# A change to a kernel

A Trainium2 kernel in raw Bass for eight cores. Each change is traced through the code before it is run; then its result is given, and at the end why.

## The inputs

From the reference program:

~~~python
kernel_name = 'mk_seq_postln_d1_jaxref_1024_450b25'
~~~

The reference program's inputs, by name, type and shape, before any split over the cores:

~~~text
L0_attn_input_tensor: float32 [8, 4096, 1024]
L0_attn_ln_gamma: float32 [1024]
L0_attn_ln_beta: float32 [1024]
L0_attn_W_in: float32 [1024, 4232]
L0_attn_b_in: float32 [4232]
L0_attn_A_log: float32 [8]
L0_attn_D_skip: float32 [8]
L0_attn_dt_bias: float32 [8]
L0_attn_W_out: float32 [2048, 1024]
L0_attn_b_out: float32 [1024]
L0_ffn_U1: float32 [1024, 256]
L0_ffn_V1: float32 [256, 4096]
L0_ffn_b1: float32 [4096]
L0_ffn_U2: float32 [4096, 256]
L0_ffn_V2: float32 [256, 1024]
L0_ffn_b2: float32 [1024]
~~~

## The kernel

This version passes the check below. Parts that the changes do not touch are left out, as marked.

~~~python
import numpy as np
from contextlib import ExitStack
import concourse.bass as bass
import concourse.mybir as mybir
from concourse.bass import AP
from concourse.bass_utils import run_bass_kernel_spmd
F32 = mybir.dt.float32
I32 = mybir.dt.int32
AF = mybir.ActivationFunctionType
ALU = mybir.AluOpType
D = 1024
SEQ = 4096
HEADS = 8
T = 512
NT = SEQ // T
NC = 4
EPS = 1e-5
RING = 6
WZ, WX, WO, WU2, WU1, WV1, WV2, WP = 0, 16, 32, 48, 56, 58, 66, 68
TZ, TX, TO = WZ, WX, WO
TP = 48
PAIR = {1: 4, 2: 5, 3: 3, 4: 0, 5: 1, 6: 6, 7: 2}
RAW = {1: 0, 2: 2, 6: 3}
COMB = {4: 0, 5: 1, 7: 2, 3: 3}
def build_nc():
    nc = bass.Bass("TRN2", target_bir_lowering=False)
    ctx = ExitStack()
    def din(name, shape):
        return nc.dram_tensor(name, shape, F32, kind="ExternalInput")
    dx = din("x", [SEQ, D])
    dxf = din("xf", [8, 128, SEQ])
    dw = din("wst", [84, 128, 1024])
# ... lines 33 to 50 left out
    dout = nc.dram_tensor("out", [SEQ, D], F32, kind="ExternalOutput")
    dscr = nc.dram_tensor("scr", [2, 8, T], F32, kind="Internal")
    dwt = nc.dram_tensor("wt", [64, 128, 1024], F32, kind="Internal")
    def sb(name, *shape):
        return ctx.enter_context(nc.sbuf_tensor(name, list(shape), F32))
# ... lines 56 to 59 left out
    xs = [sb("xs0", 128, NC, 512), sb("xs1", 128, NC, 512)]
    M = [sb("M0", 128, 2, 2, 384), sb("M1", 128, 2, 2, 384)]
    W = sb("W", 128, 2, 384)
    abc = sb("abc", 128, 2, T)
    S = sb("S", 128, 4608)
    MV = [sb("MV0", 128, T), sb("MV1", 128, T)]
# ... lines 66 to 68 left out
    ring = sb("ring", 128, RING, 1024)
    wbc = sb("wbcS", 128, 8, 128)
    wdt = sb("wdtS", 128, 8, 8)
    PT = sb("PT", 128, 2, T)
    Hs = sb("Hs", 128, 4, T)
# ... lines 74 to 85 left out
    b1 = sb("b1S", 128, 32)
# ... lines 87 to 105 left out
    hp = [S[:, 3072 + i * 768:3072 + (i + 1) * 768].rearrange("p (a b) -> p a b", a=3) for i in range(2)]
    tw = [S[:, i * 2048:(i + 1) * 2048].rearrange("p (a b) -> p a b", a=4) for i in range(2)]
    tw += [uT[1][:, i * 4:(i + 1) * 4, :] for i in range(2)]
    Wf = xst[1]
    Rb, Mb = xst[0][:, 0:512], xst[0][:, 512:1024]
    QT = PT
    PS = ctx.enter_context(nc.psum_tensor("PS", [128, 4096], F32))
    def ps(bank, n=512, off=0, p0=0, pn=128):
        return PS[p0:p0 + pn, bank * 512 + off:bank * 512 + off + n]
    def sem(name):
        return ctx.enter_context(nc.semaphore(name))
    pe_lnb, pe_dt, pe_bc, pe_z, pe_atm, pe_btm, pe_g = (
        sem(n) for n in ("pe_lnb", "pe_dt", "pe_bc", "pe_z", "pe_atm", "pe_btm", "pe_g"))
    pe_t, pe_p, pe_h, pe_q, pe_f, pe_xs, pe_y, pe_hinc, pe_o = (
        sem(n) for n in ("pe_t", "pe_p", "pe_h", "pe_q", "pe_f", "pe_xs", "pe_y", "pe_hinc", "pe_o"))
    pe_zp, pe_xp, pe_op, pe_xw = (sem(n) for n in ("pe_zp", "pe_xp", "pe_op", "pe_xw"))
    v_u = sem("v_u")
    v_pro, v_st, v_dg, v_na, v_bc, v_a, v_stk, v_gb = (
        sem(n) for n in ("v_pro", "v_st", "v_dg", "v_na", "v_bc", "v_a", "v_stk", "v_gb"))
    v_x1T, v_e, v_mv, v_m, v_qt, v_xs, v_f, v_out, v_g, v_h, v_o, v_x1 = (
        sem(n) for n in ("v_x1T", "v_e", "v_mv", "v_m", "v_qt", "v_xs", "v_f", "v_out", "v_g", "v_h",
                         "v_o", "v_x1"))
    v_zc, v_xp, v_op, v_s3, v_sy, v_su, v_hp = (
        sem(n) for n in ("v_zc", "v_xp", "v_op", "v_s3", "v_sy", "v_su", "v_hp"))
    s_pro, s_l, s_w, s_z, s_e, s_mv, s_p, s_gelu, s_rm, s_uT, s_zc = (
        sem(n) for n in ("s_pro", "s_l", "s_w", "s_z", "s_e", "s_mv", "s_p", "s_gelu", "s_rm", "s_uT", "s_zc"))
    g_bw, g_b2, g_tw = (sem(n) for n in ("g_bw", "g_b2", "g_tw"))
    d_res, d_out, d_scr, d_r, d_xf, d_abc = (
        sem(n) for n in ("d_res", "d_out", "d_scr", "d_r", "d_xf", "d_abc"))
    d_xst = [sem("d_xst%d" % i) for i in range(2)]
    d_tl, d_ts = ([sem("%s%d" % (n, i)) for i in range(4)] for n in ("d_tl", "d_ts"))
    d_w = [sem("d_w%d" % i) for i in range(RING)]
    d_late, d_xf0 = sem("d_late"), sem("d_xf0")
    d_row = [sem("d_row%d" % i) for i in range(NC)]
    n_res, n_late = 12, 6
    d_ts_all = [16 * (6 + 4)] * 4
    def zbase(j, q):
        return 28 * (j - 1) + 7 * q
    def xbase(j, g):
        return 14 * (j - 1) + 7 * g
    def z_weights(j, q, ns):
        return [((dw, WZ + 4 * q + RAW[n]) if n in RAW else (dwt, TZ + 4 * q + COMB[n]), pe_zp, zbase(j, q) + n)
                for n in ns]
    def o_weights(j, q, ns):
        return [((dw, WO + 4 * q + RAW[n]) if n in RAW else (dwt, TO + 4 * q + COMB[n]), pe_op, zbase(j, q) + n)
                for n in ns]
    def x_weights(j, g, ns):
        out = []
        for n in ns:
            for h in range(2):
                if n in RAW:
                    place = (dw, WX + 8 * g + 4 * h + RAW[n])
                else:
                    place = (dwt, TX + 8 * g + 4 * h + COMB[n])
                out.append((place, pe_xp, xbase(j, g) + n))
        return out
    first, rest = (1, 2, 3, 4), (5, 6, 7)
    stream = []
# ... lines 164 to 172 left out
    for j in range(1, NT + 1):
        if j < NT:
            stream += z_weights(j, 0, first + rest)
        stream += [((dw, WU1 + i), pe_p, 2 * j) for i in range(2)]
        for p in range(16):
            if p % 2 == 0:
                stream += [((dw, WV1 + p // 2), pe_h, 32 * (j - 1) + 2 * p + 4)]
            if p:
                stream += [((None, p - 1), pe_q, 16 * (j - 1) + p)]
        stream += [((None, 15), pe_q, 16 * j)]
        if j < NT:
            stream += x_weights(j, 0, (1,))
        stream += [((dw, WV2 + i), pe_f, 4 * j) for i in range(2)]
# ... lines 186 to 188 left out
            stream += x_weights(j, 1, first + rest) + o_weights(j, 1, first + rest)
            stream += z_weights(j, 3, first + rest)
            stream += o_weights(j, 2, first + rest) + o_weights(j, 3, first + rest)
    landings, landed = [0] * RING, []
    for n, ((tensor, _), _, _) in enumerate(stream):
        landings[n % RING] += 16 if tensor else 32
        landed.append(landings[n % RING])
    def sync_program(e):
        for dst, src in (
            (ident[:], dident.ap()), (ones[:], dones.ap()), (gam[:], dgam.ap()), (bet[:], dbet.ap()),
            (wdt[:], dwdt.ap()), (wbc[:], dwbc.ap()), (bdt[:], dbdt.ap()), (dtb[:], ddtb.ap()),
            (Acol[:], dalog.ap()), (bBs[:], dbB.ap()), (bCs[64:128], dbC.ap()), (bz[:], dbz.ap()),
        ):
            e.dma_start(out=dst, in_=src).then_inc(d_res, 16)
        for n, ((tensor, place), _, _) in enumerate(stream):
            if n == n_first:
                for i in range(4):
                    e.wait_ge(d_ts[i], d_ts_all[i])
            if n == RING:
                for dst, src in (
                    (mask[:], dmask.ap()), (Dbc[:], AP(ddsk, 0, [[0, 128], [1, 8]])),
                    (bxb[:], AP(dbx, 0, [[0, 128], [1, 2048]])), (bob[:], AP(dbo, 0, [[0, 128], [1, 1024]])),
                    (b2b[:], AP(db2, 0, [[0, 128], [1, 1024]])), (b1[:], db1.ap()),
                ):
                    e.dma_start(out=dst, in_=src).then_inc(d_late, 16)
            if n >= RING:
                _, done, count = stream[n - RING]
                e.wait_ge(done, count)
            if tensor is None:
                e.dma_start(out=ring[:, n % RING, 0:512],
                            in_=AP(dwt, (TP + place) * 131072, [[1024, 128], [1, 512]])).then_inc(d_w[n % RING], 16)
                e.dma_start(out=ring[:, n % RING, 512:896],
                            in_=AP(dw, (WP + place) * 131072, [[1024, 128], [1, 384]])).then_inc(d_w[n % RING], 16)
                continue
            e.dma_start(out=ring[:, n % RING], in_=AP(tensor, place * 131072, [[1024, 128], [1, 1024]])).then_inc(
                d_w[n % RING], 16)
        e.wait_ge(d_out, 16 * NC * NT)
    def tensor_program(e):
        taken = 0
        def slot():
            nonlocal taken
            n = taken
            taken += 1
            e.wait_ge(d_w[n % RING], landed[n])
            return ring[:, n % RING]
        def ln_broadcast(j):
# ... lines 235 to 273 left out
        def operand(n, a, combined, k, half):
            if n in (1, 2):
                return a[:, k + half * (n - 1), 0:256]
            if n in (5, 7):
                return a[:, k + (half if n == 7 else 0), 256:512]
            return combined[{4: 0, 3: 1, 6: 2}[n]][:, k, :]
# ... lines 280 to 364 left out
        def ffn(j):
# ... lines 366 to 379 left out
            for mt in range(2):
# ... lines 381 to 383 left out
                    mm = e.matmul(ps(4 + mt), w[k // 4][:, o:o + 128], x1T[:, k, :], start=(k == 0), stop=(k == 7))
                mm.then_inc(pe_p, 1)
            e.wait_ge(s_p, 2 * j + 2)
            w1, w2 = {}, {}
            def hidden(m):
                if m % 4 == 0:
                    w1[m // 4] = slot()
                if m >= 4:
                    e.wait_ge(s_gelu, 32 * j + m - 3)
                for k in range(2):
                    o = (m % 4) * 256 + k * 128
                    mm = e.matmul(ps(m % 4), w1[m // 4][:, o:o + 128], PT[:, k, :], start=(k == 0), stop=(k == 1))
                mm.then_inc(pe_h, 1)
            def second(p):
                w = slot()
                e.wait_ge(v_hp, 16 * j + p + 1)
                for n in (1, 2, 7, 3, 4, 5, 6):
                    o = PAIR[n] * 128
                    mm = e.matmul(ps(4 + (n - 1) // 2, 256, (n - 1) % 2 * 256), w[:, o:o + 128],
                                  operand(n, Hs[:, 2 * (p % 2):2 * (p % 2) + 2], hp[p % 2], 0, 1)
                                  if n in (1, 2, 5, 7) else hp[p % 2][:, {4: 0, 3: 1, 6: 2}[n], :],
                                  start=(p == 0 and n in (1, 3, 5, 7)), stop=(p == 15), skip_group_check=True)
                mm.then_inc(pe_q, 1)
            hidden(0)
            hidden(1)
            for p in range(1, 16):
                hidden(2 * p)
                hidden(2 * p + 1)
                second(p - 1)
            second(15)
        def ffn_out(j):
            w = [slot(), slot()]
            e.wait_ge(v_qt, j + 1)
            for c in range(NC):
                if c >= 2:
                    e.wait_ge(v_f, 4 * j + c - 1)
                for n2 in range(2):
                    for k2 in range(2):
                        mm = e.matmul(ps(4 + 2 * (c % 2) + n2), QT[:, k2, c * 128:(c + 1) * 128],
                                      w[k2][:, n2 * 512:(n2 + 1) * 512], start=(k2 == 0), stop=(k2 == 1))
                mm.then_inc(pe_f, 1)
# ... lines 425 to 569 left out
    def vector_program(e):
# ... lines 571 to 586 left out
        def ln_rows(c, done):
            e.drain()
            for i in range(2):
                for h in range(2):
                    e.bn_stats(bst[:, c + i, h, :], r[:, c + i, h * 512:(h + 1) * 512])
            e.drain()
            for i in range(2):
                e.bn_aggr(mv[:, c + i, :], bst[:, c + i, :, :].rearrange("p a b -> p (a b)"))
            rsqrt(slice(c, c + 2))
            for i in range(c, c + 2):
                e.tensor_scalar(r[:, i, :], r[:, i, :], mv[:, i, 0:1], rs[:, i:i + 1],
                                ALU.subtract, ALU.mult).then_inc(done, 1)
        def row_stats(j, c):
            if j:
                e.wait_ge(d_xst[c % 2], 16 * (2 * (j - 1) + c // 2 + 1))
                rows = xst[c % 2][:]
            else:
                e.wait_ge(d_row[c], 16)
                rows = r[:, c, :]
            for i in range(2):
                st = e.bn_stats(bst[:, c, i, :], rows[:, i * 512:(i + 1) * 512])
            if j:
                st.then_inc(v_st, 1)
        def row_scales(j):
            e.drain()
            for c in range(NC):
                e.bn_aggr(mv[:, c, :], bst[:, c, :, :].rearrange("p a b -> p (a b)"))
            rsqrt(slice(0, NC))
            e.scalar_tensor_tensor(nm[:], mv[:, :, 0], -1.0, rs[:], ALU.mult, ALU.mult)
            e.drain()
        def row_diagonals(j):
            if j == 0:
                e.wait_ge(d_res, 16 * n_res)
            e.drain()
            for c in range(NC):
                e.tensor_scalar_mul(Wf[:, c * 128:(c + 1) * 128], ident[:], rs[:, c:c + 1])
            for c in range(NC):
                dg = e.tensor_scalar_mul(Wf[:, 512 + c * 128:512 + (c + 1) * 128], ident[:], nm[:, c:c + 1])
            dg.then_inc(v_dg, 1)
        def ln1(j):
            for c in range(NC):
                row_stats(j, c)
            row_scales(j)
            row_diagonals(j)
# ... lines 631 to 662 left out
        def columns(j):
            if j == 0:
                e.wait_ge(d_late, 16 * n_late)
            e.wait_ge(pe_btm, j + 1)
            if j:
                e.wait_ge(g_bw, 4 * j)
            e.tensor_copy(Btm[:], ps(4, 256).rearrange("p (a b) -> p a b", a=NC))
            e.wait_ge(pe_g, j + 1)
            e.tensor_tensor(Gm[:, 0, :], ps(7, 384), mask[:], ALU.mult)
            e.tensor_tensor(Gm[:, 1, :], ps(5, 384), mask[:], ALU.mult)
            e.wait_ge(pe_atm, j + 1)
            e.tensor_copy(atm[:], ps(6, 384).rearrange("p (a b) -> p a b", a=NC))
            e.drain().then_inc(v_gb, 1)
        def differences(j, q):
            n = 4 * j + q
            m = M[q % 2]
            e.wait_ge(d_abc, 16 * (n + 1))
            if n >= 2:
                e.wait_ge(pe_y, 2 * n - 2)
            for b in range(2):
                for hh in range(2):
                    h, t0 = 2 * q + hh, b * 256
                    e.tensor_scalar(m[:, b, hh, 0:256], abc[:, hh, t0:t0 + 256],
                                    atm[:, 2 * b, 32 + h:33 + h], 0.0, ALU.subtract, ALU.min)
                    dif = e.tensor_scalar(m[:, b, hh, 256:384], abc[:, hh, t0 + 128:t0 + 256],
                                          atm[:, 2 * b + 1, 32 + h:33 + h], 0.0, ALU.subtract, ALU.min)
            dif.then_inc(v_e, 1)
        def masks(j, q, b):
            n = 4 * j + q
            m = M[q % 2]
            e.drain()
            for hh in range(2):
                h = 2 * q + hh
                e.tensor_scalar_mul(W[:, hh, 0:256], Gm[:, b, 0:256], atm[:, 2 * b, h:h + 1])
                e.tensor_scalar_mul(W[:, hh, 256:384], Gm[:, b, 256:384], atm[:, 2 * b + 1, h:h + 1])
            e.drain()
            if b == 0:
                e.wait_ge(s_e, n + 1)
            e.tensor_tensor(m[:, b], m[:, b], W[:], ALU.mult)
            e.drain()
            for hh in range(2):
                h = 2 * q + hh
                for o in (0, 256):
                    dd = e.scalar_tensor_tensor(m[:, b, hh, o:o + 128], ident[:], Dbc[:, h:h + 1],
                                                m[:, b, hh, o:o + 128], ALU.mult, ALU.add)
            dd.then_inc(v_m, 1)
        def carries(j, q):
            e.wait_ge(s_mv, 4 * j + q + 1)
            e.tensor_copy(el[q % 2][:], MV[q % 2][:, 255:512:256])
            e.drain()
            e.tensor_tensor(MV[q % 2][:], MV[q % 2][:], C2[:], ALU.mult).then_inc(v_mv, 1)
        def all_masks(j, q):
            differences(j, q)
            carries(j, q)
            masks(j, q, 0)
            masks(j, q, 1)
# ... lines 719 to 743 left out
        def x_sum(j, g, n):
            e.wait_ge(pe_xp, xbase(j, g) + n)
            bank = 0 if n in (1, 3, 5, 7) else 2
            p = PS[:, bank * 512:(bank + 2) * 512].rearrange("p (a b) -> p a b", a=2)
            fh, c = {1: (0, 0), 2: (0, 0), 3: (1, 0), 4: (1, 2), 5: (1, 2), 6: (1, 0), 7: (0, 2)}[n]
            dst = xs[fh][:, c:c + 2, :]
            if n in (1, 3, 4, 7):
                bias = bxb[:, (2 * g + fh) * 512:(2 * g + fh + 1) * 512]
                for i in range(2):
                    ev = e.tensor_tensor(dst[:, i, :], p[:, i, :], bias, ALU.add)
            else:
                e.drain()
                ev = e.tensor_tensor(dst, p, dst, ALU.add)
            ev.then_inc(v_xp, 1)
# ... lines 758 to 779 left out
        def scaled(j, i):
            u = uT[j % 2][:, 2 * i:2 * i + 2, :]
            e.tensor_tensor(u, u, Rb.unsqueeze(1).broadcast_to([128, 2, 512]), ALU.mult)
            e.drain()
            e.tensor_tensor(u, u, Mb.unsqueeze(1).broadcast_to([128, 2, 512]), ALU.add).then_inc(v_u, 1)
# ... lines 785 to 806 left out
        def o_out(j, q, c):
            e.wait_ge(pe_o, 16 * j + 4 * q + c + 1)
            e.tensor_tensor(r[:, c, :], PS[:, 2 * (c % 2) * 512:2 * (c % 2) * 512 + 1024], r[:, c, :],
                            ALU.add).then_inc(v_o, 1)
        def ffn_sum(j, c):
            e.wait_ge(pe_f, 4 * j + c + 1)
            e.wait_ge(g_b2, 4 * j + c + 1)
            b0 = 2048 + 1024 * (c % 2)
            e.drain()
            e.tensor_tensor(r[:, c, :], PS[:, b0:b0 + 1024], r[:, c, :], ALU.add).then_inc(v_f, 1)
        def x1_copies(j):
            for f in range(8):
                e.wait_ge(pe_t, 8 * j + f + 1)
                e.tensor_copy(uT[j % 2][:, f, :], ps(f % 4)).then_inc(v_x1T, 1)
        def hidden_parts(j, p):
            h, o = Hs[:, 2 * (p % 2):2 * (p % 2) + 2], hp[p % 2]
            a11, a12, a21, a22 = h[:, 0, 0:256], h[:, 1, 0:256], h[:, 0, 256:512], h[:, 1, 256:512]
            e.wait_ge(s_gelu, 32 * j + 2 * p + 2)
            if 16 * j + p >= 2:
                e.wait_ge(pe_q, 16 * j + p - 1)
            e.tensor_tensor(o[:, 0], a21, a22, ALU.add)
            e.drain()
            e.tensor_tensor(o[:, 1], o[:, 0], a11, ALU.subtract)
            e.tensor_tensor(a21, a11, a21, ALU.subtract)
            e.drain()
            e.tensor_tensor(o[:, 2], a12, o[:, 1], ALU.subtract).then_inc(v_hp, 1)
        def q_copies(j):
            e.wait_ge(pe_q, 16 * (j + 1))
            def p(n):
                return ps(4 + (n - 1) // 2, 256, (n - 1) % 2 * 256)
            q11, q12, q21, q22 = QT[:, 0, 0:256], QT[:, 1, 0:256], QT[:, 0, 256:512], QT[:, 1, 256:512]
            e.tensor_copy(q11, p(1))
            e.drain()
            e.tensor_tensor(q12, p(3), q11, ALU.add)
            e.drain()
            e.tensor_tensor(q22, p(5), q12, ALU.add)
            e.tensor_tensor(q11, p(2), q11, ALU.add)
            e.drain()
            e.tensor_tensor(q21, p(7), q22, ALU.add)
            e.tensor_tensor(q12, p(4), q12, ALU.add)
            e.drain()
            e.tensor_tensor(q22, p(4), q22, ALU.add)
            e.tensor_tensor(q12, p(6), q12, ALU.add)
            e.drain().then_inc(v_qt, 1)
# ... lines 851 to 918 left out
        for j in range(1, NT):
# ... lines 920 to 923 left out
            columns(j)
            x1_copies(j - 1)
            differences(j, 0)
            hidden_parts(j - 1, 0)
            carries(j, 0)
            hidden_parts(j - 1, 1)
            masks(j, 0, 0)
            hidden_parts(j - 1, 2)
            masks(j, 0, 1)
            hidden_parts(j - 1, 3)
            differences(j, 1)
            for i in range(4):
                hidden_parts(j - 1, 4 + i)
                if j + 1 < NT:
                    row_stats(j + 1, i)
            hidden_parts(j - 1, 8)
            if j + 1 < NT:
                row_scales(j + 1)
            hidden_parts(j - 1, 9)
            if j + 1 < NT:
                row_diagonals(j + 1)
            for p in range(10, 16):
                hidden_parts(j - 1, p)
            q_copies(j - 1)
            x_sum(j, 0, 1)
            ffn_sum(j - 1, 0)
# ... lines 950 to 1027 left out
        j = NT - 1
        ln_rows(2, v_x1)
        x1_copies(j)
        for p in range(16):
            hidden_parts(j, p)
        q_copies(j)
        ffn_sum(j, 0)
        ffn_sum(j, 1)
# ... lines 1036 to 1039 left out
    def scalar_program(e):
        def ln_copies(j):
            e.wait_ge(pe_lnb, j + 1)
            e.activation(Rb, ps(6), AF.Identity)
            e.activation(Mb, ps(7), AF.Identity).then_inc(s_rm, 1)
        def affine(j):
            for f in range(8):
                e.wait_ge(v_u, 4 * j + f // 2 + 1)
                e.activation(uT[j % 2][:, f, :], uT[j % 2][:, f, :], AF.Identity, scale=gam[:, f:f + 1],
                             bias=bet[:, f:f + 1]).then_inc(s_uT, 1)
        def silu(q):
            for i in range(4):
                ft = 4 * q + i
                e.wait_ge(pe_z, ft + 1)
                e.activation(sz[q % 2][:, i, :], ps(i % 2), AF.Silu, bias=bz[:, ft:ft + 1]).then_inc(s_z, 1)
# ... lines 1055 to 1080 left out
        def softplus(j):
            e.wait_ge(v_na, j + 1)
            e.activation(dtl, dtn, AF.Exp)
            e.drain()
            e.activation(dtl, dtl, AF.Ln, bias=ones[64:72, 0:1]).then_inc(s_l, 1)
        def step_weights(j):
            e.wait_ge(v_a, j + 1)
            for b in range(2):
                bs = slice(b * 256, (b + 1) * 256)
                wx = e.activation(wT[:, bs], aT[:, bs], AF.Exp, scale=-1.0, bias=aT[:, b * 256 + 255:b * 256 + 256])
            wx.then_inc(s_w, 1)
        def hidden(j):
            for mt in range(2):
                e.wait_ge(pe_p, 2 * j + mt + 1)
                e.activation(PT[:, mt, :], ps(4 + mt), AF.Identity).then_inc(s_p, 1)
            for m in range(32):
                n = 32 * j + m
                e.wait_ge(pe_h, n + 1)
                if n >= 4:
                    e.wait_ge(pe_q, n // 2 - 1)
                e.activation(Hs[:, m % 4], ps(m % 4), AF.Gelu_apprx_tanh, bias=b1[:, m:m + 1]).then_inc(s_gelu, 1)
        e.dma_start(out=uT[0][:], in_=AP(dxf, 0, [[SEQ, 128], [128 * SEQ, 8], [1, T]])).then_inc(d_xf0, 16)
        e.wait_ge(d_res, 16 * n_res)
        e.activation(Acol[:], Acol[:], AF.Exp).then_inc(s_pro, 1)
        ln_copies(0)
        affine(0)
# ... lines 1107 to 1144 left out
    def gpsimd_program(e):
# ... lines 1146 to 1155 left out
        def load_features(j):
            if j >= 2:
                e.wait_ge(pe_p, 2 * (j - 1))
            else:
                for i in range(2, 4):
                    e.wait_ge(d_ts[i], d_ts_all[i])
            e.dma_start(out=uT[j % 2][:], in_=AP(dxf, j * T, [[SEQ, 128], [128 * SEQ, 8], [1, T]])).then_inc(d_xf, 16)
# ... lines 1163 to 1169 left out
        def weighted_b(j, q):
            n = 4 * j + q
            if q == 0:
                e.wait_ge(v_gb, j + 1)
            if n >= 2:
                e.wait_ge(pe_hinc, 2 * n - 2)
            for c in range(NC):
                for hh in range(2):
                    h = 64 + 2 * q + hh
                    bw = e.tensor_scalar(Bw[q % 2][:, c, hh, :], Btm[:, c, :], atm[:, c, h:h + 1], None, ALU.mult)
            bw.then_inc(g_bw, 1)
        def parts(i):
            place = 4 * (i // 2) * 131072 + i % 2 * 512
            raw = AP(dw, place, [[1024, 128], [131072, 4], [1, 512]])
            if i < 24:
                return raw, [AP(dwt, place, [[1024, 128], [131072, 4], [1, 512]])]
            return raw, [AP(dwt, (TP + 4 * (i - 24)) * 131072 + c * 128, [[1024, 128], [131072, 4], [1, 128]])
                         for c in range(4)]
        def load_part(i):
            if i >= 4:
                e.wait_ge(d_ts[i % 4], 16 * (i // 4))
            e.dma_start(out=tw[i % 4], in_=parts(i)[0]).then_inc(d_tl[i % 4], 16)
        def combine(i):
            t = tw[i % 4]
            if i + 2 < 28:
                load_part(i + 2)
            e.wait_ge(d_tl[i % 4], 16 * (i // 4 + 1))
            e.tensor_tensor(t[:, 0], t[:, 1], t[:, 0], ALU.subtract)
            e.tensor_tensor(t[:, 1], t[:, 3], t[:, 1], ALU.subtract).then_inc(g_tw, 1)
            e.wait_ge(g_tw, 3 * i + 1)
            e.tensor_tensor(t[:, 3], t[:, 3], t[:, 0], ALU.subtract).then_inc(g_tw, 1)
            e.wait_ge(g_tw, 3 * i + 2)
            e.tensor_tensor(t[:, 2], t[:, 2], t[:, 3], ALU.subtract).then_inc(g_tw, 1)
            e.wait_ge(g_tw, 3 * i + 3)
            stores = parts(i)[1]
            for c, out in enumerate(stores):
                src = t if len(stores) == 1 else t[:, c].rearrange("p (a b) -> p a b", a=4)
                e.dma_start(out=out, in_=src).then_inc(d_ts[i % 4], 16)
        def spread_first(j):
            e.wait_ge(v_a, j + 1)
            e.dma_start(out=dscr.ap()[j % 2], in_=aT[:]).then_inc(d_scr, 16)
            e.wait_ge(d_scr, 16 * (j + 1))
            spread(j, 0)
        def store(j):
            for c in range(NC):
                e.wait_ge(v_out, 4 * j + c + 1)
                e.dma_start(out=AP(dout, (j * T + c * 128) * D, [[D, 128], [1, D]]), in_=r[:, c, :]).then_inc(d_out, 16)
        def load_residual(j):
            e.wait_ge(d_out, 16 * NC * j)
            e.dma_start(out=r[:], in_=AP(dx, j * T * D, [[D, 128], [128 * D, NC], [1, D]])).then_inc(d_r, 16)
        def add_b2(j):
            e.wait_ge(pe_t, 8 * (j + 1))
            for c in range(NC):
                e.tensor_tensor(r[:, c, :], r[:, c, :], b2b[:], ALU.add).then_inc(g_b2, 1)
# ... lines 1224 to 1243 left out
            combine(i)
        load_features(1)
        weighted_b(0, 3)
        for j in range(1, NT):
            spread_first(j)
            weighted_b(j, 0)
            spread(j, 1)
# ... lines 1251 to 1272 left out
def _prep_shared(L0_attn_W_in, L0_attn_b_in, L0_attn_A_log, L0_attn_D_skip,
# ... lines 1274 to 1280 left out
    wz = W[:, 0:2048].reshape(2, 4, 128, 4, 2, 256).transpose(3, 0, 4, 2, 1, 5).reshape(16, 128, 1024)
    wx = W[:, 2048:4096].reshape(2, 2, 2, 128, 2, 2, 512).transpose(4, 1, 0, 5, 3, 2, 6).reshape(16, 128, 1024)
    wo = f(L0_attn_W_out).reshape(4, 2, 2, 128, 2, 512).transpose(0, 1, 4, 3, 2, 5).reshape(16, 128, 1024)
    u1 = f(L0_ffn_U1).reshape(2, 4, 128, 256).transpose(0, 2, 1, 3).reshape(2, 128, 1024)
    v1 = f(L0_ffn_V1).reshape(2, 128, 8, 4, 128).transpose(2, 1, 3, 0, 4).reshape(8, 128, 1024)
    u2 = f(L0_ffn_U2).reshape(2, 8, 2, 128, 2, 128).transpose(0, 2, 4, 3, 1, 5).reshape(8, 128, 1024)
    up = f(L0_ffn_U2).reshape(16, 2, 128, 2, 128)
    wp = np.zeros((16, 128, 1024), np.float32)
    for i, (kh, fh) in enumerate(((0, 0), (1, 0), (1, 1))):
        wp[:, :, i * 128:(i + 1) * 128] = up[:, kh, :, fh, :]
    v2 = f(L0_ffn_V2).reshape(2, 128, 1024)
    m["wst"] = c(np.concatenate([wz, wx, wo, u2, u1, v1, v2, wp], axis=0))
    m["wbc"] = c(W[:, 4096:4224].reshape(8, 128, 128).transpose(1, 0, 2))
    m["wdt"] = c(W[:, 4224:4232].reshape(8, 128, 8).transpose(1, 0, 2))
    m["bz"] = c(b[0:2048].reshape(16, 128).T)
# ... lines 1296 to 1333 left out
~~~

## The check

Each version is built for the chip and then run in the instruction-level simulator with its race detector on. The run must end, and the outputs must be finite and agree with the reference within bounds. A version can fail by a data race, a semaphore race, a deadlock, NaN or inf, wrong values, a read of memory that it has not written, or a refusal by the build. The simulator fills memory that was never written with NaN and refuses most reads of bytes that still belong to an earlier tile.

## Change 1, to the kernel above

~~~diff
--- before.py
+++ after.py
@@ -16,10 +16,14 @@
 NC = 4
 EPS = 1e-5
 RING = 6
-WZ, WX, WO, WU2, WU1, WV1, WV2, WP = 0, 16, 32, 48, 56, 58, 66, 68
+WZ, WX, WO, WU2, WV1, WU1, WV2, WP, WH = 0, 16, 32, 48, 56, 64, 66, 68, 76
 TZ, TX, TO = WZ, WX, WO
-TP = 48
-PAIR = {1: 4, 2: 5, 3: 3, 4: 0, 5: 1, 6: 6, 7: 2}
+TP, TH = 48, 56
+H_ORDER = ((1, 4, 3), (2, 5, 6, 7))
+H_AT = {1: 0, 4: 256, 3: 512, 2: 0, 6: 256, 5: 512, 7: 768}
+U_ORDER = ((1, 2, 7), (3, 4, 5, 6))
+U_AT = {1: 0, 2: 256, 7: 512, 6: 0, 4: 256, 5: 512, 3: 768}
+H_FIRST = (3, 1, 0, 2)
 RAW = {1: 0, 2: 2, 6: 3}
 COMB = {4: 0, 5: 1, 7: 2, 3: 3}
 def build_nc():
@@ -109,6 +113,8 @@
     Wf = xst[1]
     Rb, Mb = xst[0][:, 0:512], xst[0][:, 512:1024]
     QT = PT
+    hb = [Hs, xs[0]]
+    sp = [xs[1][:, 0, 0:256], xs[1][:, 0, 256:512], xs[1][:, 1, 0:256], xs[1][:, 1, 256:512]]
     PS = ctx.enter_context(nc.psum_tensor("PS", [128, 4096], F32))
     def ps(bank, n=512, off=0, p0=0, pn=128):
         return PS[p0:p0 + pn, bank * 512 + off:bank * 512 + off + n]
@@ -118,17 +124,18 @@
         sem(n) for n in ("pe_lnb", "pe_dt", "pe_bc", "pe_z", "pe_atm", "pe_btm", "pe_g"))
     pe_t, pe_p, pe_h, pe_q, pe_f, pe_xs, pe_y, pe_hinc, pe_o = (
         sem(n) for n in ("pe_t", "pe_p", "pe_h", "pe_q", "pe_f", "pe_xs", "pe_y", "pe_hinc", "pe_o"))
-    pe_zp, pe_xp, pe_op, pe_xw = (sem(n) for n in ("pe_zp", "pe_xp", "pe_op", "pe_xw"))
+    pe_zp, pe_xp, pe_op, pe_xw, pe_hp = (sem(n) for n in ("pe_zp", "pe_xp", "pe_op", "pe_xw", "pe_hp"))
     v_u = sem("v_u")
     v_pro, v_st, v_dg, v_na, v_bc, v_a, v_stk, v_gb = (
         sem(n) for n in ("v_pro", "v_st", "v_dg", "v_na", "v_bc", "v_a", "v_stk", "v_gb"))
     v_x1T, v_e, v_mv, v_m, v_qt, v_xs, v_f, v_out, v_g, v_h, v_o, v_x1 = (
         sem(n) for n in ("v_x1T", "v_e", "v_mv", "v_m", "v_qt", "v_xs", "v_f", "v_out", "v_g", "v_h",
                          "v_o", "v_x1"))
-    v_zc, v_xp, v_op, v_s3, v_sy, v_su, v_hp = (
-        sem(n) for n in ("v_zc", "v_xp", "v_op", "v_s3", "v_sy", "v_su", "v_hp"))
-    s_pro, s_l, s_w, s_z, s_e, s_mv, s_p, s_gelu, s_rm, s_uT, s_zc = (
-        sem(n) for n in ("s_pro", "s_l", "s_w", "s_z", "s_e", "s_mv", "s_p", "s_gelu", "s_rm", "s_uT", "s_zc"))
+    v_zc, v_xp, v_op, v_s3, v_sy, v_su, v_hp, v_hc, v_sp = (
+        sem(n) for n in ("v_zc", "v_xp", "v_op", "v_s3", "v_sy", "v_su", "v_hp", "v_hc", "v_sp"))
+    s_pro, s_l, s_w, s_z, s_e, s_mv, s_p, s_gelu, s_rm, s_uT, s_zc, s_hc = (
+        sem(n) for n in ("s_pro", "s_l", "s_w", "s_z", "s_e", "s_mv", "s_p", "s_gelu", "s_rm", "s_uT", "s_zc",
+                         "s_hc"))
     g_bw, g_b2, g_tw = (sem(n) for n in ("g_bw", "g_b2", "g_tw"))
     d_res, d_out, d_scr, d_r, d_xf, d_abc = (
         sem(n) for n in ("d_res", "d_out", "d_scr", "d_r", "d_xf", "d_abc"))
@@ -138,11 +145,19 @@
     d_late, d_xf0 = sem("d_late"), sem("d_xf0")
     d_row = [sem("d_row%d" % i) for i in range(NC)]
     n_res, n_late = 12, 6
-    d_ts_all = [16 * (6 + 4)] * 4
+    part_buffer = [i % 4 if i < 28 else i % 2 for i in range(32)]
+    stores_of = [1 if i < 24 else 2 for i in range(32)]
+    loads_to = [16 * part_buffer[:i + 1].count(part_buffer[i]) for i in range(32)]
+    stores_before = [16 * sum(stores_of[k] for k in range(i) if part_buffer[k] == part_buffer[i]) for i in range(32)]
+    d_ts_all = [16 * sum(stores_of[k] for k in range(32) if part_buffer[k] == b) for b in range(4)]
     def zbase(j, q):
         return 28 * (j - 1) + 7 * q
     def xbase(j, g):
         return 14 * (j - 1) + 7 * g
+    def hbase(j, d):
+        return 49 * j + 7 * (d - 1)
+    def hsums(j, d):
+        return 21 * j + 3 * (d - 1)
     def z_weights(j, q, ns):
         return [((dw, WZ + 4 * q + RAW[n]) if n in RAW else (dwt, TZ + 4 * q + COMB[n]), pe_zp, zbase(j, q) + n)
                 for n in ns]
@@ -174,12 +189,12 @@
         if j < NT:
             stream += z_weights(j, 0, first + rest)
         stream += [((dw, WU1 + i), pe_p, 2 * j) for i in range(2)]
-        for p in range(16):
-            if p % 2 == 0:
-                stream += [((dw, WV1 + p // 2), pe_h, 32 * (j - 1) + 2 * p + 4)]
-            if p:
-                stream += [((None, p - 1), pe_q, 16 * (j - 1) + p)]
-        stream += [((None, 15), pe_q, 16 * j)]
+        stream += [(("first", 0), pe_h, 4 * j)]
+        for d in range(1, 9):
+            for i in range(2):
+                if d < 8:
+                    stream += [(("hidden", (d, i)), pe_hp, hbase(j - 1, d) + (3, 7)[i])]
+                stream += [(("second", (d - 1, i)), pe_q, 16 * (j - 1) + 2 * d - 1 + i)]
         if j < NT:
             stream += x_weights(j, 0, (1,))
         stream += [((dw, WV2 + i), pe_f, 4 * j) for i in range(2)]
@@ -189,9 +204,27 @@
             stream += x_weights(j, 1, first + rest) + o_weights(j, 1, first + rest)
             stream += z_weights(j, 3, first + rest)
             stream += o_weights(j, 2, first + rest) + o_weights(j, 3, first + rest)
+    def pieces(kind, place):
+        def src(tensor, where, column, dims):
+            return AP(tensor, where * 131072 + column, [[1024, 128]] + dims)
+        if kind == "first":
+            return [(0, 4, 256, src(dw, WV1, 0, [[131072, 4], [1, 256]]))]
+        if kind == "hidden":
+            d, i = place
+            if i == 0:
+                return [(0, 1, 256, src(dw, WH + d, 0, [[1, 256]])),
+                        (256, 2, 256, src(dwt, TH + d, 0, [[768, 2], [1, 256]]))]
+            return [(0, 1, 512, src(dw, WH + d, 256, [[1, 512]])), (512, 1, 512, src(dwt, TH + d, 256, [[1, 512]]))]
+        if kind == "second":
+            d, i = place
+            if i == 0:
+                return [(0, 1, 512, src(dw, WP + d, 0, [[1, 512]])), (512, 1, 256, src(dwt, TP + d, 512, [[1, 256]]))]
+            return [(0, 1, 256, src(dw, WP + d, 512, [[1, 256]])), (256, 1, 512, src(dwt, TP + d, 0, [[1, 512]])),
+                    (768, 1, 256, src(dwt, TP + d, 768, [[1, 256]]))]
+        return [(0, 1, 1024, src(kind, place, 0, [[1, 1024]]))]
     landings, landed = [0] * RING, []
-    for n, ((tensor, _), _, _) in enumerate(stream):
-        landings[n % RING] += 16 if tensor else 32
+    for n, ((kind, place), _, _) in enumerate(stream):
+        landings[n % RING] += 16 * len(pieces(kind, place))
         landed.append(landings[n % RING])
     def sync_program(e):
         for dst, src in (
@@ -200,7 +233,7 @@
             (Acol[:], dalog.ap()), (bBs[:], dbB.ap()), (bCs[64:128], dbC.ap()), (bz[:], dbz.ap()),
         ):
             e.dma_start(out=dst, in_=src).then_inc(d_res, 16)
-        for n, ((tensor, place), _, _) in enumerate(stream):
+        for n, ((kind, place), _, _) in enumerate(stream):
             if n == n_first:
                 for i in range(4):
                     e.wait_ge(d_ts[i], d_ts_all[i])
@@ -214,14 +247,11 @@
             if n >= RING:
                 _, done, count = stream[n - RING]
                 e.wait_ge(done, count)
-            if tensor is None:
-                e.dma_start(out=ring[:, n % RING, 0:512],
-                            in_=AP(dwt, (TP + place) * 131072, [[1024, 128], [1, 512]])).then_inc(d_w[n % RING], 16)
-                e.dma_start(out=ring[:, n % RING, 512:896],
-                            in_=AP(dw, (WP + place) * 131072, [[1024, 128], [1, 384]])).then_inc(d_w[n % RING], 16)
-                continue
-            e.dma_start(out=ring[:, n % RING], in_=AP(tensor, place * 131072, [[1024, 128], [1, 1024]])).then_inc(
-                d_w[n % RING], 16)
+            for column, count, width, src in pieces(kind, place):
+                dst = ring[:, n % RING, column:column + count * width]
+                if count > 1:
+                    dst = dst.rearrange("p (a b) -> p a b", a=count)
+                e.dma_start(out=dst, in_=src).then_inc(d_w[n % RING], 16)
         e.wait_ge(d_out, 16 * NC * NT)
     def tensor_program(e):
         taken = 0
@@ -384,33 +414,75 @@
                     mm = e.matmul(ps(4 + mt), w[k // 4][:, o:o + 128], x1T[:, k, :], start=(k == 0), stop=(k == 7))
                 mm.then_inc(pe_p, 1)
             e.wait_ge(s_p, 2 * j + 2)
-            w1, w2 = {}, {}
-            def hidden(m):
-                if m % 4 == 0:
-                    w1[m // 4] = slot()
-                if m >= 4:
-                    e.wait_ge(s_gelu, 32 * j + m - 3)
+            w = slot()
+            for m in range(4):
                 for k in range(2):
-                    o = (m % 4) * 256 + k * 128
-                    mm = e.matmul(ps(m % 4), w1[m // 4][:, o:o + 128], PT[:, k, :], start=(k == 0), stop=(k == 1))
+                    o = (2 * k + m % 2) * 256 + m // 2 * 128
+                    mm = e.matmul(ps(H_FIRST[m]), w[:, o:o + 128], PT[:, k, :], start=(k == 0), stop=(k == 1))
                 mm.then_inc(pe_h, 1)
-            def second(p):
+            inputs = {1: PT[:, 0, 0:256], 2: PT[:, 1, 0:256], 7: PT[:, 1, 256:512], 4: sp[0], 3: sp[1], 6: sp[2],
+                      5: sp[3]}
+            def hidden(d, n, w):
+                a, x2, x = 3 * d % 4, (3 * d + 1) % 4, (3 * d + 2) % 4
+                if n == 1:
+                    if d >= 3:
+                        e.wait_ge(v_hc, hsums(j, d - 2) + 3)
+                    elif d == 2:
+                        e.wait_ge(s_gelu, 16 * j + 2)
+                    else:
+                        e.wait_ge(s_gelu, 16 * j + 1)
+                elif n == 4:
+                    if d >= 2:
+                        e.wait_ge(v_hc, hsums(j, d - 1) + 1)
+                    else:
+                        e.wait_ge(v_sp, j + 1)
+                else:
+                    done, count = {3: (s_hc, hsums(j, d) + 1), 2: (s_gelu, 16 * j + 2 * d), 5: (s_hc, hsums(j, d) + 3),
+                                   6: (s_hc, hsums(j, d) + 2), 7: (v_hc, hsums(j, d) + 2)}[n]
+                    e.wait_ge(done, count)
+                bank = {2: x2, 4: x, 6: x}[n] if n in (2, 4, 6) else a
+                for i in range(2):
+                    o = H_AT[n] + i * 128
+                    mm = e.matmul(ps(bank, 256, i * 256), w[:, o:o + 128], inputs[n],
+                                  start=(n in (1, 2, 4) and i == 0), stop=True, skip_group_check=True)
+                mm.then_inc(pe_hp, 1)
+            def second(d, part, lo, hi, w):
+                order = U_ORDER[part]
+                for x in range(lo, hi):
+                    i, n = x // len(order), order[x % len(order)]
+                    p = 2 * d + i
+                    if part == 0 and x == 0:
+                        e.wait_ge(s_gelu, 16 * j + 2 * d + (1 if d else 2))
+                    elif part == 1 and n == 3:
+                        e.wait_ge(v_hp, 16 * j + p + 1)
+                    h = hb[d % 2][:, 2 * i:2 * i + 2]
+                    o = U_AT[n] + i * 128
+                    mm = e.matmul(ps(4 + (n - 1) // 2, 256, (n - 1) % 2 * 256), w[:, o:o + 128],
+                                  operand(n, h, hp[i], 0, 1) if n in (1, 2, 5, 7)
+                                  else hp[i][:, {4: 0, 3: 1, 6: 2}[n], :],
+                                  start=(p == 0 and n in (1, 3, 5, 7)), stop=(p == 15), skip_group_check=True)
+                if hi == 2 * len(order):
+                    mm.then_inc(pe_q, 1)
+            for d in range(1, 8):
                 w = slot()
-                e.wait_ge(v_hp, 16 * j + p + 1)
-                for n in (1, 2, 7, 3, 4, 5, 6):
-                    o = PAIR[n] * 128
-                    mm = e.matmul(ps(4 + (n - 1) // 2, 256, (n - 1) % 2 * 256), w[:, o:o + 128],
-                                  operand(n, Hs[:, 2 * (p % 2):2 * (p % 2) + 2], hp[p % 2], 0, 1)
-                                  if n in (1, 2, 5, 7) else hp[p % 2][:, {4: 0, 3: 1, 6: 2}[n], :],
-                                  start=(p == 0 and n in (1, 3, 5, 7)), stop=(p == 15), skip_group_check=True)
-                mm.then_inc(pe_q, 1)
-            hidden(0)
-            hidden(1)
-            for p in range(1, 16):
-                hidden(2 * p)
-                hidden(2 * p + 1)
-                second(p - 1)
-            second(15)
+                hidden(d, 1, w)
+                u = slot()
+                second(d - 1, 0, 0, 2, u)
+                hidden(d, 4, w)
+                second(d - 1, 0, 2, 4, u)
+                hidden(d, 3, w)
+                second(d - 1, 0, 4, 6, u)
+                w = slot()
+                hidden(d, 2, w)
+                u = slot()
+                second(d - 1, 1, 0, 2, u)
+                hidden(d, 5, w)
+                second(d - 1, 1, 2, 4, u)
+                hidden(d, 6, w)
+                second(d - 1, 1, 4, 8, u)
+                hidden(d, 7, w)
+            second(7, 0, 0, 6, slot())
+            second(7, 1, 0, 8, slot())
         def ffn_out(j):
             w = [slot(), slot()]
             e.wait_ge(v_qt, j + 1)
@@ -687,14 +759,15 @@
                     dif = e.tensor_scalar(m[:, b, hh, 256:384], abc[:, hh, t0 + 128:t0 + 256],
                                           atm[:, 2 * b + 1, 32 + h:33 + h], 0.0, ALU.subtract, ALU.min)
             dif.then_inc(v_e, 1)
-        def masks(j, q, b):
-            n = 4 * j + q
-            m = M[q % 2]
+        def mask_weights(j, q, b):
             e.drain()
             for hh in range(2):
                 h = 2 * q + hh
                 e.tensor_scalar_mul(W[:, hh, 0:256], Gm[:, b, 0:256], atm[:, 2 * b, h:h + 1])
                 e.tensor_scalar_mul(W[:, hh, 256:384], Gm[:, b, 256:384], atm[:, 2 * b + 1, h:h + 1])
+        def mask_ends(j, q, b):
+            n = 4 * j + q
+            m = M[q % 2]
             e.drain()
             if b == 0:
                 e.wait_ge(s_e, n + 1)
@@ -706,6 +779,9 @@
                     dd = e.scalar_tensor_tensor(m[:, b, hh, o:o + 128], ident[:], Dbc[:, h:h + 1],
                                                 m[:, b, hh, o:o + 128], ALU.mult, ALU.add)
             dd.then_inc(v_m, 1)
+        def masks(j, q, b):
+            mask_weights(j, q, b)
+            mask_ends(j, q, b)
         def carries(j, q):
             e.wait_ge(s_mv, 4 * j + q + 1)
             e.tensor_copy(el[q % 2][:], MV[q % 2][:, 255:512:256])
@@ -818,18 +894,36 @@
             for f in range(8):
                 e.wait_ge(pe_t, 8 * j + f + 1)
                 e.tensor_copy(uT[j % 2][:, f, :], ps(f % 4)).then_inc(v_x1T, 1)
-        def hidden_parts(j, p):
-            h, o = Hs[:, 2 * (p % 2):2 * (p % 2) + 2], hp[p % 2]
-            a11, a12, a21, a22 = h[:, 0, 0:256], h[:, 1, 0:256], h[:, 0, 256:512], h[:, 1, 256:512]
-            e.wait_ge(s_gelu, 32 * j + 2 * p + 2)
-            if 16 * j + p >= 2:
-                e.wait_ge(pe_q, 16 * j + p - 1)
-            e.tensor_tensor(o[:, 0], a21, a22, ALU.add)
-            e.drain()
-            e.tensor_tensor(o[:, 1], o[:, 0], a11, ALU.subtract)
-            e.tensor_tensor(a21, a11, a21, ALU.subtract)
-            e.drain()
-            e.tensor_tensor(o[:, 2], a12, o[:, 1], ALU.subtract).then_inc(v_hp, 1)
+        def input_parts(j):
+            a11, a12, a21, a22 = PT[:, 0, 0:256], PT[:, 1, 0:256], PT[:, 0, 256:512], PT[:, 1, 256:512]
+            e.wait_ge(s_p, 2 * j + 2)
+            e.tensor_tensor(sp[0], a21, a22, ALU.add)
+            e.tensor_tensor(sp[3], a11, a21, ALU.subtract)
+            e.drain()
+            e.tensor_tensor(sp[1], sp[0], a11, ALU.subtract)
+            e.drain()
+            e.tensor_tensor(sp[2], a12, sp[1], ALU.subtract).then_inc(v_sp, 1)
+        def hidden_sums(j, d):
+            h = hb[d % 2].rearrange("p (i f) t -> p f i t", f=2)
+            a, x2, x = 3 * d % 4, (3 * d + 1) % 4, (3 * d + 2) % 4
+            for n, bank, at, put, dst in ((2, x2, 4, 1, h[:, 0, :, 0:256]), (5, a, 5, 2, h[:, 1, :, 256:512]),
+                                          (6, x, 6, 3, h[:, 1, :, 0:256])):
+                e.wait_ge(pe_hp, hbase(j, d) + at)
+                e.wait_ge(s_hc, hsums(j, d) + put)
+                e.tensor_tensor(dst, ps(bank).rearrange("p (a b) -> p a b", a=2), dst, ALU.add).then_inc(v_hc, 1)
+        def hidden_parts(j, d):
+            e.wait_ge(s_gelu, 16 * j + 2 * d + 2)
+            if 8 * j + d:
+                e.wait_ge(pe_q, 16 * j + 2 * d)
+            for i in range(2):
+                h, o = hb[d % 2][:, 2 * i:2 * i + 2], hp[i]
+                a11, a12, a21, a22 = h[:, 0, 0:256], h[:, 1, 0:256], h[:, 0, 256:512], h[:, 1, 256:512]
+                e.tensor_tensor(o[:, 0], a21, a22, ALU.add)
+                e.drain()
+                e.tensor_tensor(o[:, 1], o[:, 0], a11, ALU.subtract)
+                e.tensor_tensor(a21, a11, a21, ALU.subtract)
+                e.drain()
+                e.tensor_tensor(o[:, 2], a12, o[:, 1], ALU.subtract).then_inc(v_hp, 1)
         def q_copies(j):
             e.wait_ge(pe_q, 16 * (j + 1))
             def p(n):
@@ -924,26 +1018,40 @@
             columns(j)
             x1_copies(j - 1)
             differences(j, 0)
+            input_parts(j - 1)
             hidden_parts(j - 1, 0)
             carries(j, 0)
+            hidden_sums(j - 1, 1)
+            mask_weights(j, 0, 0)
             hidden_parts(j - 1, 1)
-            masks(j, 0, 0)
+            mask_ends(j, 0, 0)
+            hidden_sums(j - 1, 2)
+            mask_weights(j, 0, 1)
             hidden_parts(j - 1, 2)
-            masks(j, 0, 1)
+            mask_ends(j, 0, 1)
+            hidden_sums(j - 1, 3)
+            differences(j, 1)
             hidden_parts(j - 1, 3)
-            differences(j, 1)
-            for i in range(4):
-                hidden_parts(j - 1, 4 + i)
-                if j + 1 < NT:
-                    row_stats(j + 1, i)
-            hidden_parts(j - 1, 8)
+            if j + 1 < NT:
+                row_stats(j + 1, 0)
+            hidden_sums(j - 1, 4)
+            if j + 1 < NT:
+                row_stats(j + 1, 1)
+            hidden_parts(j - 1, 4)
+            hidden_sums(j - 1, 5)
+            if j + 1 < NT:
+                row_stats(j + 1, 2)
+            hidden_parts(j - 1, 5)
+            if j + 1 < NT:
+                row_stats(j + 1, 3)
+            hidden_sums(j - 1, 6)
             if j + 1 < NT:
                 row_scales(j + 1)
-            hidden_parts(j - 1, 9)
+            hidden_parts(j - 1, 6)
             if j + 1 < NT:
                 row_diagonals(j + 1)
-            for p in range(10, 16):
-                hidden_parts(j - 1, p)
+            hidden_sums(j - 1, 7)
+            hidden_parts(j - 1, 7)
             q_copies(j - 1)
             x_sum(j, 0, 1)
             ffn_sum(j - 1, 0)
@@ -1028,8 +1136,11 @@
         j = NT - 1
         ln_rows(2, v_x1)
         x1_copies(j)
-        for p in range(16):
-            hidden_parts(j, p)
+        input_parts(j)
+        hidden_parts(j, 0)
+        for d in range(1, 8):
+            hidden_sums(j, d)
+            hidden_parts(j, d)
         q_copies(j)
         ffn_sum(j, 0)
         ffn_sum(j, 1)
@@ -1093,12 +1204,35 @@
             for mt in range(2):
                 e.wait_ge(pe_p, 2 * j + mt + 1)
                 e.activation(PT[:, mt, :], ps(4 + mt), AF.Identity).then_inc(s_p, 1)
-            for m in range(32):
-                n = 32 * j + m
-                e.wait_ge(pe_h, n + 1)
-                if n >= 4:
-                    e.wait_ge(pe_q, n // 2 - 1)
-                e.activation(Hs[:, m % 4], ps(m % 4), AF.Gelu_apprx_tanh, bias=b1[:, m:m + 1]).then_inc(s_gelu, 1)
+            for m in range(4):
+                e.wait_ge(pe_h, 4 * j + m + 1)
+                g = e.activation(Hs[:, m], ps(H_FIRST[m]), AF.Gelu_apprx_tanh, bias=b1[:, m:m + 1])
+                if m >= 2:
+                    g.then_inc(s_gelu, 1)
+            for d in range(1, 8):
+                h = hb[d % 2]
+                quarter = h.rearrange("p (i f) t -> p f i t", f=2)
+                a, x = 3 * d % 4, (3 * d + 2) % 4
+                if d >= 2:
+                    e.wait_ge(pe_q, 16 * j + 2 * d - 2)
+                for i, (bank, dst) in enumerate(((a, quarter[:, 0, :, 0:256]), (x, quarter[:, 1, :, 256:512]),
+                                                 (a, quarter[:, 1, :, 0:256]))):
+                    e.wait_ge(pe_hp, hbase(j, d) + i + 1)
+                    e.activation(dst, ps(bank).rearrange("p (a b) -> p a b", a=2), AF.Identity).then_inc(s_hc, 1)
+                e.wait_ge(v_hc, hsums(j, d) + 1)
+                for i in range(2):
+                    m = 4 * d + 2 * i
+                    e.activation(h[:, 2 * i, 0:256], h[:, 2 * i, 0:256], AF.Gelu_apprx_tanh, bias=b1[:, m:m + 1])
+                e.wait_ge(v_hc, hsums(j, d) + 3)
+                for i in range(2):
+                    m = 4 * d + 2 * i + 1
+                    g = e.activation(h[:, 2 * i + 1], h[:, 2 * i + 1], AF.Gelu_apprx_tanh, bias=b1[:, m:m + 1])
+                g.then_inc(s_gelu, 1)
+                e.wait_ge(pe_hp, hbase(j, d) + 7)
+                for i in range(2):
+                    m = 4 * d + 2 * i
+                    g = e.activation(h[:, 2 * i, 256:512], ps(a, 256, i * 256), AF.Gelu_apprx_tanh, bias=b1[:, m:m + 1])
+                g.then_inc(s_gelu, 1)
         e.dma_start(out=uT[0][:], in_=AP(dxf, 0, [[SEQ, 128], [128 * SEQ, 8], [1, T]])).then_inc(d_xf0, 16)
         e.wait_ge(d_res, 16 * n_res)
         e.activation(Acol[:], Acol[:], AF.Exp).then_inc(s_pro, 1)
@@ -1183,17 +1317,19 @@
             raw = AP(dw, place, [[1024, 128], [131072, 4], [1, 512]])
             if i < 24:
                 return raw, [AP(dwt, place, [[1024, 128], [131072, 4], [1, 512]])]
-            return raw, [AP(dwt, (TP + 4 * (i - 24)) * 131072 + c * 128, [[1024, 128], [131072, 4], [1, 128]])
-                         for c in range(4)]
+            return raw, [AP(dwt, (TP + 2 * (i - 24) + c) * 131072, [[1024, 128], [256, 4], [1, 256]])
+                         for c in range(2)]
         def load_part(i):
-            if i >= 4:
-                e.wait_ge(d_ts[i % 4], 16 * (i // 4))
-            e.dma_start(out=tw[i % 4], in_=parts(i)[0]).then_inc(d_tl[i % 4], 16)
+            b = part_buffer[i]
+            if stores_before[i]:
+                e.wait_ge(d_ts[b], stores_before[i])
+            e.dma_start(out=tw[b], in_=parts(i)[0]).then_inc(d_tl[b], 16)
         def combine(i):
-            t = tw[i % 4]
-            if i + 2 < 28:
+            b = part_buffer[i]
+            t = tw[b]
+            if i + 2 < 30:
                 load_part(i + 2)
-            e.wait_ge(d_tl[i % 4], 16 * (i // 4 + 1))
+            e.wait_ge(d_tl[b], loads_to[i])
             e.tensor_tensor(t[:, 0], t[:, 1], t[:, 0], ALU.subtract)
             e.tensor_tensor(t[:, 1], t[:, 3], t[:, 1], ALU.subtract).then_inc(g_tw, 1)
             e.wait_ge(g_tw, 3 * i + 1)
@@ -1203,8 +1339,10 @@
             e.wait_ge(g_tw, 3 * i + 3)
             stores = parts(i)[1]
             for c, out in enumerate(stores):
-                src = t if len(stores) == 1 else t[:, c].rearrange("p (a b) -> p a b", a=4)
-                e.dma_start(out=out, in_=src).then_inc(d_ts[i % 4], 16)
+                src = t if len(stores) == 1 else t[:, :, c * 256:(c + 1) * 256]
+                e.dma_start(out=out, in_=src).then_inc(d_ts[b], 16)
+            if 30 <= i + 2 < 32:
+                load_part(i + 2)
         def spread_first(j):
             e.wait_ge(v_a, j + 1)
             e.dma_start(out=dscr.ap()[j % 2], in_=aT[:]).then_inc(d_scr, 16)
@@ -1244,6 +1382,8 @@
             combine(i)
         load_features(1)
         weighted_b(0, 3)
+        for i in range(28, 32):
+            combine(i)
         for j in range(1, NT):
             spread_first(j)
             weighted_b(j, 0)
@@ -1282,14 +1422,16 @@
     wx = W[:, 2048:4096].reshape(2, 2, 2, 128, 2, 2, 512).transpose(4, 1, 0, 5, 3, 2, 6).reshape(16, 128, 1024)
     wo = f(L0_attn_W_out).reshape(4, 2, 2, 128, 2, 512).transpose(0, 1, 4, 3, 2, 5).reshape(16, 128, 1024)
     u1 = f(L0_ffn_U1).reshape(2, 4, 128, 256).transpose(0, 2, 1, 3).reshape(2, 128, 1024)
-    v1 = f(L0_ffn_V1).reshape(2, 128, 8, 4, 128).transpose(2, 1, 3, 0, 4).reshape(8, 128, 1024)
+    v1 = f(L0_ffn_V1).reshape(2, 128, 2, 8, 2, 128).transpose(2, 0, 4, 1, 3, 5).reshape(8, 128, 1024)
     u2 = f(L0_ffn_U2).reshape(2, 8, 2, 128, 2, 128).transpose(0, 2, 4, 3, 1, 5).reshape(8, 128, 1024)
-    up = f(L0_ffn_U2).reshape(16, 2, 128, 2, 128)
-    wp = np.zeros((16, 128, 1024), np.float32)
+    up = f(L0_ffn_U2).reshape(8, 2, 2, 128, 2, 128).transpose(2, 4, 0, 3, 1, 5)
+    vp = f(L0_ffn_V1).reshape(2, 128, 8, 2, 2, 128).transpose(0, 4, 2, 1, 3, 5)
+    wp, wh = np.zeros((8, 128, 1024), np.float32), np.zeros((8, 128, 1024), np.float32)
     for i, (kh, fh) in enumerate(((0, 0), (1, 0), (1, 1))):
-        wp[:, :, i * 128:(i + 1) * 128] = up[:, kh, :, fh, :]
+        wp[:, :, i * 256:(i + 1) * 256] = up[kh, fh].reshape(8, 128, 256)
+        wh[:, :, i * 256:(i + 1) * 256] = vp[kh, fh].reshape(8, 128, 256)
     v2 = f(L0_ffn_V2).reshape(2, 128, 1024)
-    m["wst"] = c(np.concatenate([wz, wx, wo, u2, u1, v1, v2, wp], axis=0))
+    m["wst"] = c(np.concatenate([wz, wx, wo, u2, v1, u1, v2, wp, wh], axis=0))
     m["wbc"] = c(W[:, 4096:4224].reshape(8, 128, 128).transpose(1, 0, 2))
     m["wdt"] = c(W[:, 4224:4232].reshape(8, 128, 8).transpose(1, 0, 2))
     m["bz"] = c(b[0:2048].reshape(16, 128).T)
~~~

### Trace

1. The hunks, in order.
 - Constants: V1 moves to places 56–63, U1 to 64, WH is 76; TH is 56. H_AT, U_AT and the order tables are new.
 - Aliases: `hb = [Hs, xs[0]]`; `sp` is four quarters of `xs[1]`.
 - Semaphores pe_hp, v_hc, v_sp, s_hc; part bookkeeping for 32 parts.
 - Stream and `pieces`: one or more DMAs per ring slot.
 - PE `ffn`: V1 as seven products per d in banks 0–3, interleaved with the U2 products in banks 4–7.
 - Vector: `masks` split; `input_parts`, `hidden_sums`, and `hidden_parts` per pair; new call order.
 - ScalarE `hidden`: copies to hb, then gelu.
 - GpSimd: parts 28–31, two stores each from part 24.
 - Host: v1 reordered, wp and wh packed.

2. Host layout. 48+8+8+2+2+8+8 = 84 places, matching `dw`. v1 gives block 4·half+2k+f with columns (d,i,128). Slot "first" lands four 256-wide blocks, and `(2*k+m%2)*256+m//2*128` with m=2i+f selects k, f, i properly. Part 28 starts at place 4·14 = 56 = WV1; its stores go to TP+8 = 56 = TH. Part 31 ends at 63, the last place of `dwt`.

3. Combined weights. `combine` leaves t0=B12−B11, t1=B22−B12, t3=B22−t0, t2=B21−t3, for products 4, 5, 3, 7. Stores put them at columns 0, 256, 768, 512 in that order. Hidden piece 0 fetches B11 and, by stride 768, t0 and t3: H_AT 1:0, 4:256, 3:512. Piece 1 fetches B21, B22, then t1, t2: 0, 256, 512, 768. The U2 pieces likewise give 1:0, 2:256, 7:512 and 6:0, 4:256, 5:512, 3:768. All agree.

4. Algebra. Inputs are a21+a22 (4), that minus a11 (3), a12 minus that (6), a11−a21 (5). Bank a collects 1, 1+3, 1+3+5, 1+3+5+7. Bank x collects 4, then 4+6; x2 holds 2. Outputs are a11=1+2, a12=(1+3)+(4+6), a22=4+(1+3+5), a21=1+3+5+7, the same sums `q_copies` forms.

5. Accumulation bits. Only n in (1,2,4) with i=0 starts. Does i=1 then add to stale data? The start clears the whole 2 KiB bank's bits, as the Trainium skill's PSUM page states, so the other 256 columns are overwritten. Products 3, 5, 6, 7 find bits set in both halves. Stop has no hardware effect.

6. Bank handover. d=1: a,x2,x = 3,0,1; d=2: 2,3,0; d=3: 1,2,3; d=7: 1,2,3.
 - d=1 n=1 writes bank 3 after s_gelu 16j+1. That increment comes from m=2, so m=0 (bank 3), m=1 (bank 1) and m=2 (bank 0) are read.
 - d=2 n=1 writes bank 2 after s_gelu 16j+2, which covers m=3. d=3 n=1 writes bank 1, the x of d=1, after v_hc hsums(j,1)+3.
 - n=4 writes the previous x2 after v_hc +1. n=2 writes the previous a after s_gelu 16j+2d, which follows the read of product 7.
 - Inside d: n=3 waits for s_hc +1, n=5 for +3, n=6 for +2, n=7 for v_hc +2. Every reader of the bank being written has finished.
 After d=7, `second(7,1,...)` waits for v_hp, hence s_gelu 16j+16, so the later x product finds banks 0 and 1 drained.

7. Banks 4–7. Part 0 no longer waits for v_hp. Could it overwrite bank 7 while `columns(j)` reads it? Vector runs `columns(j)` before `x1_copies(j - 1)`; the U1 products read those copies as x1T. The waits for them are in left-out lines of `ffn`, but `s_p` is awaited after those products and the old U1 products needed the same copies. The starts at p=0 are n=1, 7 then 3, 5, one per bank, and the partner follows without a start.

8. hb reuse. ScalarE at d≥2 waits for `pe_q` 16j+2d−2, both parts of d−2. `hidden_parts(j,d)` waits for pe_q 16j+2d before rewriting hp, which is both parts of d−1. Part 0 reads a11, a12, a22 only, after s_gelu 2d+1: that increment follows the a11 gelu and both odd-row gelus. Vector meanwhile rewrites a21, which part 0 never reads; part 1 waits for v_hp per p. No conflict.

9. xs as scratch. ScalarE first writes xs[0] at d=1, after pe_hp; vector writes sp after s_p 2j+2. PE's readers of the old xs precede these on PE. The next writer printed, `x_sum(j, 0, 1)`, follows `q_copies`, which waits for pe_q 16(j+1), after all PE reads. Some xs users are in left-out lines.

10. Deadlock in the d loop. PE for d=1: n=1, n=4 (v_sp) and n=3, each followed by two products of second(0) part 0, then n=2, part 1 (v_hp 1, 2), n=5, n=6, n=7. Vector does `input_parts`, `hidden_parts(0)`, then `hidden_sums(1)`. `hidden_parts(0)` needs s_gelu 2 only from this pass. For middle d, `hidden_parts(d)` needs product 7 of d and second(d−1), both issued before the point where PE waits for it. ScalarE's copies of d+1 need pe_q 2d, also earlier. At d=8 only two seconds remain. No cycle.

11. Vector's mask work between. `carries(j,0)` waits for s_mv, and `mask_ends` for s_e. Exps are left out. The old order already put carries before `hidden_parts(1)`, on which old ScalarE m=6 depended, so these exps come before `hidden(j-1)`. `mask_weights` starts with a drain, so W is not overwritten under a read.

12. Ring. Slots are taken as hidden(d,0), second(d−1,0), hidden(d,1), second(d−1,1); the stream has that order. Releases are hbase+3, 2d−1, hbase+7, 2d. pe_q rises at hi=6 and hi=8, 16 per j; pe_h 4 and s_gelu 2+14 = 16 per j. `landed` sums 16 per piece, and a semaphore carries one slot's load at a time.

13. Parts. Load 28 waits for d_ts[0] ≥ 16·(6+2) = 128; combine 28 waits for d_tl[0] 128. Load 30 is issued after 28's stores and waits for 160. Final totals are 192 for buffers 0 and 1, 128 for 2 and 3. `load_features(1)` waits only for 2 and 3, complete by part 27. Could the late 28–31 meet another user of S, or hold up sync at n_first? Sync's wait uses `d_ts_all`; part of the vector side of S and n_first's value are left out, and the printed lines show no conflict.

14. Operands. `hidden_sums` takes one PSUM input; shapes are [128,2,256] on both sides. Rearranging `hb` splits only free dimensions. The chained use of sp and the in-place use of a21 have drains between.

15. Weighing: the riskiest new access is the interleaved reuse of banks 0–3, closed by the waits of step 6, among them `v_hc, hsums(j, d - 2) + 3` and `s_gelu, 16 * j + 2 * d`. What stays open is S under late parts and unseen users of xs. The forecast is a pass.

Verdict before the run: it passes the check (chance of passing: 77 in 100).

### Result

The version passed the check. It also gave the right result on a Trainium2 chip.

## Why change 1 passed

A near version deadlocked:

~~~text
DeadlockException: Deadlock detected!
simulate(): machine quiescent with 5 timeline(s) still parked — deadlock:
  Core 0: PL waits for an instruction of its own.
  Core 0: PL is stuck at I-21063 (EventSemaphore, just before kernel.py:1326): d_ts0 (Sem178) is 128 and must be >= 160. PL I-21073 (DMACopy, kernel.py:1343) would add 16, but comes 10 instructions after this wait, on the same engine; 3 more instructions would add to it.
[cut]
~~~

From that version to this one:

~~~diff
--- before.py
+++ after.py
@@ -1328,5 +1328,5 @@
             b = part_buffer[i]
             t = tw[b]
-            if i + 2 < 32:
+            if i + 2 < 30:
                 load_part(i + 2)
             e.wait_ge(d_tl[b], loads_to[i])
@@ -1342,4 +1342,6 @@
                 src = t if len(stores) == 1 else t[:, :, c * 256:(c + 1) * 256]
                 e.dma_start(out=out, in_=src).then_inc(d_ts[b], 16)
+            if 30 <= i + 2 < 32:
+                load_part(i + 2)
         def spread_first(j):
             e.wait_ge(v_a, j + 1)
~~~

The tightest place is the reuse of two staging buffers by `part_buffer = [i % 4 if i < 28 else i % 2 for i in range(32)]`. Parts 28 and 30 both use buffer 0, 29 and 31 buffer 1, so a load two parts ahead now waits for the current part's own stores.

`stores_before[30]` is 160: six parts (0 to 20) store once, parts 24 and 28 twice, ten increments of 16. The near version calls `load_part(30)` at the start of `combine(28)`, when only eight stores, 128, have been issued. Its message shows this: d_ts0 "is 128 and must be >= 160", with the missing DMACopy 10 instructions later on the same engine. The rule comes from the message and the code: a queue blocked on a wait never reaches its own later increment. The other four parked timelines are likely consequences.

Here `if i + 2 < 30:` keeps the early load for parts up to 29, and `if 30 <= i + 2 < 32:` issues loads 30 and 31 after the stores of 28 and 29. Load 28 still fits early: it needs 128, complete with part 24's stores.

The new PE, Vector and ScalarE handover holds through the `s_gelu`, `s_hc`, `v_hc` and `v_hp` waits.

The trace in hindsight. The forecast was right. Step 13 decided it: "Load 30 is issued after 28's stores and waits for 160" is the very order that the near version lacks. The closing step named the reuse of banks 0–3 as riskiest, a sound point that the near run does not test.

These four phrases are false, none against the verdict. Step 1's "four quarters" is wrong: the `sp` slices cover rows 0 and 1 of the four in `xs[1]`, which is half of it. Step 7's "the partner follows" holds for three banks; product 7 is alone in bank 7. The accumulation still works. Step 8's "s_gelu 2d+1" holds for d≥1; at d=0 the code waits for 2. Step 10 puts all of part 1 before n=5, but the code interleaves it, and the wait for v_hp 2 comes after n=6; `hidden_parts(0)` supplies both counts, so there is still no cycle. The other numbers recount.

Steps 7, 9, 11 and 13 leaned on left-out lines of `ffn`, the users of xs, the exps, `n_first` and the Vector's use of S. The result settles those doubts for the check; on the chip it shows only a right result in that run.

To carry over. When a change moves prefetched loads onto fewer buffers, recount for each load the stores its wait needs, and check that every one of them is issued before that wait on the same queue.
